# A change to a kernel

A Trainium2 kernel in raw Bass. Each change is traced through the code before it is run; then its result is given, and at the end why.

## The inputs

From the reference program:

~~~python
kernel_name = 'mk_macaron_d1_jaxref_r8_19b785'
_drawn_inputs = setup_inputs
def setup_inputs(seed: int=0):
    np.random.seed(seed)
    _w = jnp.asarray
    def _L0_attn_setup():
        import jax, jax.numpy as jnp
        from jax import lax
        import numpy as np
        D_MODEL, D_INNER, D_STATE, D_CONV, DT_RANK = (128, 256, 16, 4, 64)
        B, L = (2, 128)
        key = jax.random.key(seed)
        ks = jax.random.split(key, 10)
        s = lambda *sh: 1.0 / np.sqrt(sh[0])
        return {'x': jax.random.normal(ks[0], (B, L, D_MODEL), jnp.float32), 'W_in': jax.random.normal(ks[1], (D_MODEL, 2 * D_INNER), jnp.float32) * s(D_MODEL), 'conv_w': jax.random.normal(ks[2], (D_INNER, D_CONV), jnp.float32) * s(D_CONV), 'conv_b': jax.random.normal(ks[3], (D_INNER,), jnp.float32) * 0.1, 'W_x': jax.random.normal(ks[4], (D_INNER, DT_RANK + 2 * D_STATE), jnp.float32) * s(D_INNER), 'W_dt': jax.random.normal(ks[5], (DT_RANK, D_INNER), jnp.float32) * s(DT_RANK), 'b_dt': jax.random.uniform(ks[6], (D_INNER,), jnp.float32, -4.0, -2.0), 'A_log': jnp.log(jnp.broadcast_to(jnp.arange(1, D_STATE + 1, dtype=jnp.float32), (D_INNER, D_STATE))), 'D_param': jnp.ones((D_INNER,), jnp.float32), 'W_out': jax.random.normal(ks[7], (D_INNER, D_MODEL), jnp.float32) * s(D_INNER)}
    _L0_attn_in = _L0_attn_setup()
    def _L0_ffn_setup():
        import jax, jax.numpy as jnp
        import numpy as np
        B, S, H = (2, 128, 128)
        E, F = (8, 512)
        GATE_TEMP = 0.1
        key = jax.random.key(seed)
        ks = jax.random.split(key, 6)
        s_h = 1.0 / np.sqrt(H)
        s_f = 1.0 / np.sqrt(F)
        return {'hidden_states': jax.random.normal(ks[0], (B, S, H), dtype=jnp.float32), 'w_router': jax.random.normal(ks[1], (H, E), dtype=jnp.float32) * s_h, 'w_gating': jax.random.normal(ks[2], (H, E), dtype=jnp.float32) * s_h, 'w_gate': jax.random.normal(ks[3], (E, H, F), dtype=jnp.float32) * s_h, 'w_up': jax.random.normal(ks[4], (E, H, F), dtype=jnp.float32) * s_h, 'w_down': jax.random.normal(ks[5], (E, F, H), dtype=jnp.float32) * s_f}
    _L0_ffn_in = _L0_ffn_setup()
    _d = {'L0_attn_x': _L0_attn_in['x'], 'L0_attn_W_in': _L0_attn_in['W_in'], 'L0_attn_conv_w': _L0_attn_in['conv_w'], 'L0_attn_conv_b': _L0_attn_in['conv_b'], 'L0_attn_W_x': _L0_attn_in['W_x'], 'L0_attn_W_dt': _L0_attn_in['W_dt'], 'L0_attn_b_dt': _L0_attn_in['b_dt'], 'L0_attn_A_log': _L0_attn_in['A_log'], 'L0_attn_D_param': _L0_attn_in['D_param'], 'L0_attn_W_out': _L0_attn_in['W_out'], 'L0_ffn_w_router': _L0_ffn_in['w_router'], 'L0_ffn_w_gating': _L0_ffn_in['w_gating'], 'L0_ffn_w_gate': _L0_ffn_in['w_gate'], 'L0_ffn_w_up': _L0_ffn_in['w_up'], 'L0_ffn_w_down': _L0_ffn_in['w_down']}
    _x0 = _d['L0_attn_x']
    _d['L0_attn_x'] = jax.random.normal(jax.random.fold_in(jax.random.key(seed), 1), (4, 1024, 128), dtype=_x0.dtype)
    del _x0
    return _d
def setup_inputs(seed=0):
    import zlib
    import numpy as np
    out = dict(_drawn_inputs(seed))
    spreads = {'L0_attn_D_param': (1.0, 0.2)}
    factors = {}
    for name, (base, spread) in spreads.items():
        noise = np.random.default_rng([zlib.crc32(name.encode()), seed]).standard_normal(out[name].shape)
        drawn = base * np.exp(spread * noise) if base else spread * noise
        out[name] = jnp.asarray(drawn.astype(out[name].dtype))
    for name, factor in factors.items():
        out[name] = (out[name] * factor).astype(out[name].dtype)
    return out
~~~

## The kernel

This version passes the check below. Parts that the changes do not touch are left out, as marked.

~~~python
from contextlib import ExitStack
import numpy as np
import concourse.bass as bass
from concourse import mybir
ALU = mybir.AluOpType
ACT = mybir.ActivationFunctionType
AX = mybir.AxisListType
F32 = mybir.dt.float32
F32R = mybir.dt.float32r
P = 128
T = 512
NT = 8
SUB = T // P
E = 8
FC = 4
SLOTS = E * FC
NS = 16
RT = 64
LAG = 2
NH = LAG + 2
XR = 5
NA = 3
NG = 2
NB = 5 - NG
EPS_LN = 1e-5
EPS_CW = 1e-9
ORDER = [(0, 0), (0, 1), (0, 2), (0, 3), (1, 0), (0, 4), (1, 1), (0, 5), (1, 2), (0, 6), (1, 3), (0, 7), (1, 4), (1, 5), (1, 6), (1, 7)]
NPOS = len(ORDER)
POSITION = {kt: p for p, kt in enumerate(ORDER)}
PREP = 8
LOADR = 7
LATE = 24
LEAD = 1.6
HELD = 3.4
BURST = 2
def timetable():
    steps = []
    clock = {"pe": 0.0, "v": 0.0, "a": 0.0, "p": 0.0}
    free = [(0.0, b, None) for b in range(NB)]
    def step(*what, after=0.0, **work):
        steps.append(what)
        for e, c in work.items():
            clock[e] = after = max(clock[e], after) + c
        return after
    def give(b, sem, value, at):
        free.append((at, b, (sem, value)))
        free.sort(key=lambda f: f[0])
    def until(at):
        while clock["pe"] < at:
            yield
    def take(kept=0):
        while len(free) <= kept or free[kept][0] > clock["pe"]:
            yield
        return free.pop(0)[1:]
    ln = {"lock": False}
    xn = {"by": None, "lock": False}
    rm = {"by": None, "lock": False}
    x1, x2, ready, scanned = {}, {}, {}, {}
    acc_done, prepared = set(), set()
# ... lines 60 to 66 left out
        at = step("ln_stats", q, b, what, v=2.2, p=1.1)
# ... lines 68 to 71 left out
        at = step("ln_x", q, b, xn["by"], after=at, v=.2, a=1.3)
        ln["lock"] = False
        yield from until(at + 0.7)
        bk = yield from take()
        at = step("ln_t", q, bk, pe=.6)
# ... lines 77 to 79 left out
    def prep(p):
        kind, t = ORDER[p]
        q, b, at = yield from norm(t % XR, ("x", t) if kind == 0 else ("x2", t))
        at = step("p_xf", p, q, b, after=at, a=.6)
        give(b, "a_xf", p + 1, at)
        yield
        split = step("p_xh", p, after=at, a=.62, p=1.3)
        yield from until(at)
        bk = yield from take()
        at = step("p_logits", p, bk, pe=1.5)
        yield "logits"
        at = step("p_max", p, bk[0], after=at, v=.5)
        give(bk[0], "v_sub", p + 1, at)
        yield
        at = step("p_exp", p, after=at, a=.5)
        yield
        at = step("p_norm", p, after=at, v=.6)
# ... lines 97 to 101 left out
        at = step("p_split", p, v=.4)
        yield from until(at + 1.0)
        bk = yield from take()
        at = step("p_ct", p, bk, pe=.6)
        yield
        at = step("p_cwt", p, bk[0], after=at, a=.6)
        give(bk[0], "a_cwt", p + 1, at)
        yield from until(max(at, split))
    def scale_x(g):
        bk = yield from take()
        at = step("xc", g, bk, pe=.23, v=.7)
        give(bk[0], "v_xcf", g + 1, at)
        yield
        at = step("xc_split", g, after=at, a=.62, p=1.3)
        yield from until(at)
    def tail(p):
        kind, t = ORDER[p]
        while xn["lock"]:
            yield
        xn["lock"] = True
        at = step("acc", p, xn["by"], after=clock["pe"], a=.6)
        acc_done.add(p)
        yield from until(at)
        bk = yield from take()
        at = step("acc_t", p, bk, pe=.6)
        xn["by"] = ("m_tz", p + 1)
        xn["lock"] = False
        yield
        at = step("acc_add", p, bk[0], after=at, v=.7)
        give(bk[0], "v_x1", p + 1, at)
        if kind == 0:
            x1[t] = at
# ... lines 134 to 136 left out
        q, b, at = yield from norm(t % XR, ("x1", t))
# ... lines 138 to 140 left out
        at = step("b_xn", t, q, b, rm["by"], after=at, a=.6, v=.8)
# ... lines 142 to 157 left out
        bk = yield from take(1)
        at = step("b_x", t, bk, pe=1.4, a=.9, v=.9)
# ... lines 160 to 168 left out
        at = step("b_soft", t, after=at, a=4.8)
        yield
        at = step("b_dx", t, after=at, p=4.2)
        yield from until(at)
        at = step("b_y", t, after=at, a=1.3)
# ... lines 174 to 178 left out
    def decay(m):
        at = step("s_da", m, a=2.6 + 1.45 * BURST)
        for k in range(BURST):
            decay_at[m + k] = at
        decayed[0] = m + BURST
    def scans(t):
        def enter(n):
            bk = yield from take()
            at = step("s_b", t, n, bk, pe=.23, v=1.21)
            give(bk[0], "v_db", t * NS + n + 1, at)
# ... lines 189 to 212 left out
        at = step("s_yz", t, v=1.25)
# ... lines 214 to 216 left out
        at = step("s_split", t, rm["by"], after=at, a=1.3, p=2.6)
        rm["lock"] = True
        yield from until(at + 1.5)
        bk = yield from take()
        at = step("s_out", t, bk, pe=4.5)
# ... lines 222 to 224 left out
        at = step("s_add", t, bk[0], after=at, v=.7)
        give(bk[0], "v_x2", t + 1, at)
        x2[t] = at
    def run(gen):
        for _ in gen:
            clock["pe"] += .2
    streams = {}
    begun = {"before": 0, "scans": 0, "closing": 0}
    def advance(k):
        if k not in streams:
            return None
        w = next(streams[k], "end")
        if w == "end":
            del streams[k]
        return w
    def mamba_streams():
        t = begun["closing"]
        if "closing" not in streams and t < NT and t in scanned:
            streams["closing"] = closing(t)
            begun["closing"] += 1
        t = begun["scans"]
        if "scans" not in streams and t < NT and t in ready and ready[t] < clock["pe"]:
            streams["scans"] = scans(t)
            begun["scans"] += 1
        t = begun["before"]
        if "before" not in streams and t < NT and t in x1 and t <= begun["scans"]:
            streams["before"] = before(t)
            begun["before"] += 1
    def side(but=None):
        mamba_streams()
        for k in ("tail", "x", "prep", "closing", "before"):
            if k != but:
                advance(k)
        fill(clock["pe"] + LEAD + 1.0)
    def fill(at):
        while clock["v"] + 1.0 < at:
            mamba_streams()
            if not advance("scans"):
                break
    def finish(k):
        while k in streams:
            advance(k)
            if k in streams:
                side(k)
                clock["pe"] += .3
# ... lines 270 to 276 left out
        at = step("first_g", i, pe=.7)
        sil_at[i] = step("silu", i, after=at, a=.6)
    run(opening)
    run(scale_x(0))
    total = NPOS * SLOTS
    nd = 0
    for i in range(total):
# ... lines 284 to 292 left out
        while nd <= i - LAG:
            if nd % SLOTS == 0 and nd:
                while nd // SLOTS - 1 not in acc_done:
                    side()
                    clock["pe"] += .3
            step("down", nd, pe=.86)
# ... lines 299 to 301 left out
        if p == 0:
# ... lines 303 to 312 left out
        if r % 4 == 2:
            finish("x")
        if r % 4 == 0 and i // 4 + 1 < NPOS * E:
            if r // 4 == E - 1:
                finish("prep")
            streams["x"] = scale_x(i // 4 + 1)
# ... lines 319 to 333 left out
    def __init__(self, engine):
        self.engine, self.passed = engine, {}
    def wait_ge(self, sem, value):
        if self.passed.get(id(sem), 0) < value:
            self.passed[id(sem)] = value
            self.engine.wait_ge(sem, value)
def macaron_program(nc, x, W_in, conv_w, conv_b, W_x, W_dt, b_dt, A_log, D_param, W_out,
# ... lines 341 to 344 left out
    with ExitStack() as ctx:
        def sb(name, shape, dt=F32):
            return ctx.enter_context(nc.sbuf_tensor(name, shape, dt))
        WG = sb("WG", [P, 2, E, T], F32R)
        WU = sb("WU", [P, 2, E, T], F32R)
        WD = sb("WD", [P, E, FC, P])
        WI = sb("WI", [P, 2, T], F32R)
        WX = sb("WX", [P, 2, 2, 96], F32R)
        WT = sb("WT", [P, 2, 256], F32R)
        WO = sb("WO", [P, 2, 2, P], F32R)
        WR = sb("WR", [P, 16])
        CON = sb("CON", [P, P + NS * 2 + E])
        SEL = sb("SEL", [P, NS * 2 + E], F32R)
# ... lines 358 to 363 left out
        XT = sb("XT", [P, XR, SUB, P])
        XN = sb("XN", [P, SUB, P])
        XF = sb("XF", [P, 2, T])
        XH = sb("XH", [P, 2, 2, T], F32R)
        XC = sb("XC", [P, 2, 2, T], F32R)
        XCF = sb("XCF", [P, T])
        CW = sb("CW", [P, 2, T], F32R)
        HB = sb("HB", [P, NH, T])
# ... lines 372 to 379 left out
        pq = sb("pq", [P, SUB, E])
        sm = sb("sm", [P, SUB])
        cwhl = sb("cwhl", [P, SUB, 2, E])
        RM = sb("RM", [P, 4, T], F32R)
        DTI = RM[:, 3, :]
        BC = sb("BC", [P, 2, T], F32R)
        XS = sb("XS", [P, 2, 2, T + 4])
        HT = sb("HT", [P, 2, 3])
        SZ = sb("SZ", [P, 2, 2, T])
        Y = sb("Y", [P, 2, 2, T])
        DX = sb("DX", [P, 2, 2, T])
        DA = sb("DA", [P, NA, 2, T])
        HS = sb("HS", [P, 3, 2, T])
        car = sb("car", [P, 2, NS])
        PS = ctx.enter_context(nc.psum_tensor("PS", [P, 8, T], F32))
        ident = CON[:, 0:P]
        S = {}
        for n in ("c_small c_con o_x init sel_s w_hi w_lo dv "
                  "m_g m_u m_dn m_tr m_lg m_ct m_cb m_tz m_win m_wx m_wt m_b m_c m_wo "
                  "a_sil a_cwh a_acc a_xn a_xf a_xh a_exp a_cwt a_neg a_rmh a_win a_tap a_yc a_ych a_dbl a_abs a_relu a_sexp a_soft a_yd a_da a_yh "
                  "v_h v_xcf v_cwl v_ve v_nm v_sub v_norm v_cw v_x1 v_mset v_rm v_halo v_cv v_bc v_db v_sc v_hc v_yz v_x2 "
                  "p_cwl p_rs p_xl p_ycl p_dt p_dx p_y p_yl").split():
            S[n] = ctx.enter_context(nc.semaphore(n))
        for t in range(NT):
            S[f"c_x{t}"] = ctx.enter_context(nc.semaphore(f"c_x{t}"))
        for e in range(E):
            for k in "gud":
                S[f"c_w{k}{e}"] = ctx.enter_context(nc.semaphore(f"c_w{k}{e}"))
        NCON, NSMALL = 3, 13
        def f32(ap):
            return ap.bitcast(F32)
        def bank(b):
            return PS[:, NG + 3 + b, :]
# ... lines 413 to 416 left out
        def stage(e, k):
            return (HS[:, 0, k, :], HS[:, 1, k, :], HS[:, 2, k, :], DX[:, 1, k, :])[e % 4]
        def gate(i):
            return PS[:, i % NG, :]
        def up(i):
            return PS[:, NG + i % 2, :]
        def wait_low(eng, g):
            if g:
                eng.wait_ge(S["p_cwl"], g)
            else:
                eng.wait_ge(S["v_cwl"], 1)
        def wait_count(eng, at):
            if at is not None:
                eng.wait_ge(S[at[0]], at[1])
        def wait_x(eng, what):
            kind, t = what
            if kind == "x":
                eng.wait_ge(S[f"c_x{t}"], 16)
            elif kind == "x1":
                eng.wait_ge(S["v_x1"], POSITION[0, t] + 1)
            else:
                eng.wait_ge(S["v_x2"], t + 1)
        block = ctx.enter_context(nc.Block())
        @block.sync
        def _(sy):
            wt = Waits(sy)
            def w_load(e):
                if e >= 4:
                    wt.wait_ge(S["w_lo"], 2 * (e - 4) + 1)
                sy.dma_start(stage(e, 0), w_gate[e]).then_inc(S[f"c_wg{e}"], 16)
                if e >= 4:
                    wt.wait_ge(S["w_lo"], 2 * (e - 4) + 2)
                sy.dma_start(stage(e, 1), w_up[e]).then_inc(S[f"c_wu{e}"], 16)
                sy.dma_start(WD[:, e, :, :], w_down[e].rearrange("(c p) n -> p c n", p=P)).then_inc(S[f"c_wd{e}"], 16)
            sy.dma_start(XT[:, 0, :, :], xf[0]).then_inc(S["c_x0"], 16)
            sy.dma_start(CON[:, :], const).then_inc(S["c_con"], 16)
            sy.dma_start(WR[:, 0:E], w_router).then_inc(S["c_con"], 16)
            sy.dma_start(WR[:, E:2 * E], w_gating).then_inc(S["c_con"], 16)
            for e in range(4):
                w_load(e)
            nout = 0
            for s in steps:
                if s[0] == "w_load":
                    w_load(s[1])
                elif s[0] == "small_load":
# ... lines 462 to 467 left out
                    for dst, v in ((cb_t, conv_b), (bdt_t, b_dt), (d_t, D_param)):
                        for k in range(2):
                            sy.dma_start(dst[:, k:k + 1], v.rearrange("(k p o) -> k p o", p=P, o=1)[k]).then_inc(S["c_small"], 16)
                elif s[0] == "x_load":
                    t = s[1]
                    if t >= XR:
                        wt.wait_ge(S["o_x"], 16 * (t - XR + 1))
                    sy.dma_start(XT[:, t % XR, :, :], xf[t]).then_inc(S[f"c_x{t}"], 16)
                elif s[0] == "acc_add" and ORDER[s[1]][0] == 1:
# ... lines 477 to 484 left out
        def _(pe):
            wt = Waits(pe)
            def three(o, w, m, sem, first=True, last=True):
                pe.matmul(o, w[0], m[0], start=first, stop=False)
                pe.matmul(o, w[0], m[1], start=False, stop=False)
                z = pe.matmul(o, w[1], m[0], start=False, stop=last)
                if sem:
                    z.then_inc(S[sem], 1)
            for s in steps:
# ... lines 494 to 502 left out
                elif k == "p_logits":
# ... lines 504 to 506 left out
                    for j in range(SUB):
                        z = pe.matmul(bank(b)[:, j * 16:j * 16 + 16], XF[:, p % 2, j * P:(j + 1) * P], WR[:, :],
                                      start=True, stop=True)
                    z.then_inc(S["m_lg"], 1)
                elif k == "p_ct":
                    _, p, (b, at) = s
                    wait_count(wt, at)
                    wt.wait_ge(S["v_cw"], p + 1)
                    for j in range(SUB):
                        z = pe.transpose(bank(b)[0:16, j * P:(j + 1) * P], cwhl[:, j, :, :].rearrange("p g e -> p (g e)"), ident)
                    z.then_inc(S["m_ct"], 1)
                elif k == "xc":
                    _, g, (b, at) = s
                    p, e = divmod(g, E)
                    wait_count(wt, at)
                    wt.wait_ge(S["a_cwt"], p + 1)
                    wt.wait_ge(S["sel_s"], 1)
                    pe.matmul(bank(b), SEL[:, 2 * NS + e:2 * NS + e + 1].broadcast_to([P, P]), CW[:, p % 2, :],
                              start=True, stop=True).then_inc(S["m_cb"], 1)
# ... lines 526 to 536 left out
                elif k == "first":
# ... lines 538 to 540 left out
                    g = p * E + e
                    wt.wait_ge(S["w_lo"], 2 * e + 2)
                    wt.wait_ge(S["a_cwh"], g + 1)
                    wait_low(wt, g)
                    if i >= 2:
                        wt.wait_ge(S["v_h"], i - 1)
                    cols = slice(c * P, (c + 1) * P)
                    three(up(i), (WU[:, 0, e, cols], WU[:, 1, e, cols]), (XC[:, g % 2, 0, :], XC[:, g % 2, 1, :]), "m_u")
                elif k == "down":
# ... lines 550 to 552 left out
                    if r == 0 and p:
                        wt.wait_ge(S["a_acc"], p)
                    wt.wait_ge(S[f"c_wd{e}"], 16)
                    wt.wait_ge(S["v_h"], i + 1)
                    pe.matmul(PS[:, NG + 2, :], WD[:, e, c, :], HB[:, i % NH, :], start=r == 0, stop=r == SLOTS - 1).then_inc(S["m_dn"], 1)
                elif k == "acc_t":
                    _, p, (b, at) = s
                    wait_count(wt, at)
                    wt.wait_ge(S["a_acc"], p + 1)
                    for j in range(SUB):
                        z = pe.transpose(bank(b)[:, j * P:(j + 1) * P], XN[:, j, :], ident)
                    z.then_inc(S["m_tz"], 1)
                elif k == "b_in":
                    _, t, j, (b, at) = s
# ... lines 567 to 609 left out
        def _(v):
            wt = Waits(v)
            v.memset(mhalf[:, :], -0.5).then_inc(S["init"], 1)
            v.memset(f32(BC[0:64, :, :]), 0.0).then_inc(S["init"], 1)
            v.memset(f32(CW[:, :, :]), 0.0).then_inc(S["init"], 1)
            dv = 0
            def own(z):
                nonlocal dv
                z.then_inc(S["dv"], 1)
                dv += 1
            for s in steps:
# ... lines 621 to 634 left out
                    v.tensor_scalar(ve[:, :], mv[:, :, 1], EPS_LN, None, ALU.add).then_inc(S["v_ve"], 1)
# ... lines 636 to 665 left out
                elif k == "p_cw":
                    wt.wait_ge(S["dv"], dv)
                    own(v.reciprocal(sm[:, :], sm[:, :]))
                    wt.wait_ge(S["dv"], dv)
                    own(v.tensor_tensor(pq[:, :, :], pq[:, :, :], sm[:, :].unsqueeze(2).broadcast_to([P, SUB, E]), ALU.mult))
                elif k == "p_split":
                    p = s[1]
                    wt.wait_ge(S["dv"], dv)
                    if p:
                        wt.wait_ge(S["m_ct"], p)
                    own(v.tensor_copy(cwhl[:, :, 0, :].bitcast(F32R), pq[:, :, :]))
                    wt.wait_ge(S["dv"], dv)
                    v.tensor_tensor(cwhl[:, :, 1, :].bitcast(F32R), pq[:, :, :], cwhl[:, :, 0, :], ALU.subtract).then_inc(S["v_cw"], 1)
                elif k == "xc":
                    _, g, (b, at) = s
                    wt.wait_ge(S["m_cb"], g + 1)
                    wt.wait_ge(S["a_xf"], g // E + 1)
                    if g:
                        wt.wait_ge(S["a_cwh"], g)
                        wait_low(wt, g - 1)
                    v.tensor_tensor(XCF[:, :], bank(b), XF[:, g // E % 2, :], ALU.mult).then_inc(S["v_xcf"], 1)
                elif k == "xc_split" and s[1] == 0:
                    wt.wait_ge(S["a_cwh"], 1)
                    wt.wait_ge(S["v_xcf"], 1)
                    v.tensor_tensor(XC[:, 0, 1, :], XCF[:, :], f32(XC[:, 0, 0, :]), ALU.subtract).then_inc(S["v_cwl"], 1)
                elif k == "first":
                    i = s[1]
                    H = HB[:, i % NH, :]
                    wt.wait_ge(S["a_sil"], i + 1)
                    wt.wait_ge(S["m_u"], i + 1)
                    v.tensor_tensor(H, up(i), H, ALU.mult).then_inc(S["v_h"], 1)
                elif k == "acc_add":
                    _, p, b = s
                    X = XT[:, ORDER[p][1] % XR, :, :].rearrange("p j d -> p (j d)")
                    wt.wait_ge(S["m_tz"], p + 1)
                    v.tensor_tensor(X, X, bank(b), ALU.add).then_inc(S["v_x1"], 1)
                elif k == "w_split":
                    e = s[1]
                    for kk, W in enumerate((WG, WU)):
                        wt.wait_ge(S["w_hi"], 2 * e + kk + 1)
                        wt.wait_ge(S[f"c_w{'gu'[kk]}{e}"], 16)
                        v.tensor_tensor(W[:, 1, e, :], stage(e, kk), f32(W[:, 0, e, :]), ALU.subtract).then_inc(S["w_lo"], 1)
                elif k == "sel":
                    wt.wait_ge(S["c_con"], 16 * NCON)
                    v.tensor_copy(SEL[:, :], CON[:, P:P + 2 * NS + E]).then_inc(S["sel_s"], 1)
                elif k == "set":
                    kk = s[1]
                    wt.wait_ge(S["c_small"], 16 * NSMALL)
                    if kk < 4:
                        hi, lo, src = ((WI[:, 0, :], WI[:, 1, :], stI), (WX[:, :, 0, :], WX[:, :, 1, :], stX),
# ... lines 716 to 721 left out
                        v.tensor_scalar(aneg[:, :, :], aneg[:, :, :], -1.0, None, ALU.mult).then_inc(S["v_mset"], 1)
# ... lines 723 to 727 left out
                    v.tensor_tensor(RM[:, 1, :], bank(b), f32(RM[:, 0, :]), ALU.subtract).then_inc(S["v_rm"], 1)
# ... lines 729 to 734 left out
                        v.tensor_copy(xs[:, :, 0:3], HT[:, :, :]).then_inc(S["v_halo"], 1)
# ... lines 736 to 739 left out
                    v.tensor_copy(HT[:, :, :], XS[:, t % 2, :, T:T + 3]).then_inc(S["v_halo"], 1)
# ... lines 741 to 754 left out
                    v.tensor_tensor(bc[96:128, :], bank(b)[64:96, :], f32(bc[64:96, :]), ALU.subtract).then_inc(S["v_bc"], 1)
# ... lines 756 to 764 left out
                elif k == "s_scan":
# ... lines 766 to 771 left out
                    H = HS[:, m % 3, j, :]
                    v.tensor_tensor_scan(H, DA[:, m % NA, j, :], H, car[:, j, n:n + 1] if t % 2 else 0.0,
                                         ALU.mult, ALU.add).then_inc(S["v_sc"], 1)
                elif k == "s_hc":
                    _, t, n, b = s
                    m = t * NS + n
                    H = HS[:, m % 3, :, :]
# ... lines 779 to 783 left out
                    v.tensor_tensor(H, bank(b).unsqueeze(1).broadcast_to([P, 2, T]), H, ALU.mult).then_inc(S["v_hc"], 1)
# ... lines 785 to 789 left out
                    v.tensor_tensor(y, y, SZ[:, t % 2, :, :], ALU.mult).then_inc(S["v_yz"], 1)
                elif k == "s_add":
                    _, t, b = s
                    X = XT[:, t % XR, :, :].rearrange("p j d -> p (j d)")
                    wt.wait_ge(S["m_wo"], t + 1)
                    v.tensor_tensor(X, X, bank(b), ALU.add).then_inc(S["v_x2"], 1)
        @block.scalar
        def _(a):
            wt = Waits(a)
            for s in steps:
# ... lines 800 to 812 left out
                elif k == "p_xf":
                    _, p, q, b = s
                    wt.wait_ge(S["m_tr"], q + 1)
                    if p >= 2:
                        wt.wait_ge(S["v_xcf"], (p - 1) * E)
                        wt.wait_ge(S["p_xl"], p - 1)
                    a.activation(XF[:, p % 2, :], bank(b), ACT.Copy).then_inc(S["a_xf"], 1)
                elif k == "p_xh":
                    p = s[1]
                    wt.wait_ge(S["a_xf"], p + 1)
                    if p >= 2:
                        wt.wait_ge(S["m_g"], (p - 1) * SLOTS)
                    a.activation(XH[:, p % 2, 0, :], XF[:, p % 2, :], ACT.Copy).then_inc(S["a_xh"], 1)
                elif k == "p_exp":
                    p = s[1]
                    wt.wait_ge(S["v_sub"], p + 1)
                    a.activation(lg[:, :, 0, :], lg[:, :, 0, :], ACT.Exp)
                    a.activation(lg[:, :, 1, :], lg[:, :, 1, :], ACT.Exp, scale=10.0).then_inc(S["a_exp"], 1)
                elif k == "p_cwt":
                    _, p, b = s
                    wt.wait_ge(S["m_ct"], p + 1)
                    wt.wait_ge(S["init"], 3)
                    if p >= 2:
                        wt.wait_ge(S["m_cb"], (p - 1) * E)
                    a.activation(CW[0:16, p % 2, :], bank(b)[0:16, :], ACT.Copy).then_inc(S["a_cwt"], 1)
                elif k == "xc_split":
                    g = s[1]
                    wt.wait_ge(S["v_xcf"], g + 1)
                    if g >= 2:
                        wt.wait_ge(S["m_u"], (g - 1) * FC)
                    a.activation(XC[:, g % 2, 0, :], XCF[:, :], ACT.Copy).then_inc(S["a_cwh"], 1)
                elif k == "silu":
                    i = s[1]
                    if i >= NH:
                        wt.wait_ge(S["m_dn"], i - NH + 1)
                    wt.wait_ge(S["m_g"], i + 1)
                    a.activation(HB[:, i % NH, :], gate(i), ACT.Silu).then_inc(S["a_sil"], 1)
                elif k == "acc":
                    _, p, at = s
                    wt.wait_ge(S["m_dn"], (p + 1) * SLOTS)
                    wait_count(wt, at)
                    a.activation(XN[:, :, :].rearrange("p j d -> p (j d)"), PS[:, NG + 2, :], ACT.Copy).then_inc(S["a_acc"], 1)
                elif k == "set" and s[1] == 4:
                    wt.wait_ge(S["c_small"], 16 * NSMALL)
                    a.activation(aneg[:, :, :], aneg[:, :, :], ACT.Exp).then_inc(S["a_neg"], 1)
                elif k == "b_xn":
# ... lines 859 to 933 left out
        def _(gp):
            wt = Waits(gp)
            for s in steps:
                k = s[0]
                if k == "ln_stats":
                    _, q, b, what = s
                    wt.wait_ge(S["v_ve"], q + 1)
                    wt.wait_ge(S["init"], 3)
                    if q:
                        wt.wait_ge(S["a_xn"], q)
                    gp.tensor_tensor(rs[:, :], ve[:, :], mhalf[:, :], ALU.pow).then_inc(S["p_rs"], 1)
                elif k == "p_xh":
                    p = s[1]
                    wt.wait_ge(S["a_xh"], p + 1)
                    gp.tensor_tensor(XH[:, p % 2, 1, :], XF[:, p % 2, :], f32(XH[:, p % 2, 0, :]), ALU.subtract).then_inc(S["p_xl"], 1)
                elif k == "xc_split":
                    g = s[1]
                    if g:
                        wt.wait_ge(S["a_cwh"], g + 1)
                        if g >= 2:
                            wt.wait_ge(S["m_u"], (g - 1) * FC)
                        gp.tensor_tensor(XC[:, g % 2, 1, :], XCF[:, :], f32(XC[:, g % 2, 0, :]), ALU.subtract).then_inc(S["p_cwl"], 1)
# ... lines 956 to 958 left out
                    gp.tensor_tensor(RM[:, 2 * j + 1, :], Y[:, t % 2, j, :], f32(RM[:, 2 * j, :]), ALU.subtract).then_inc(S["p_ycl"], 1)
# ... lines 960 to 964 left out
                    gp.tensor_tensor(dt, dt, DX[:, t % 2, :, :], ALU.add).then_inc(S["p_dt"], 1)
                    wt.wait_ge(S["p_dt"], t + 1)
                    gp.tensor_tensor(DX[:, t % 2, :, :], XS[:, t % 2, :, 3:3 + T], Y[:, t % 2, :, :], ALU.mult).then_inc(S["p_dx"], 1)
# ... lines 968 to 976 left out
                    gp.tensor_tensor(y, y, HS[:, m % 3, :, :], ALU.add).then_inc(S["p_y"], 1)
# ... lines 978 to 981 left out
                        gp.tensor_tensor(RM[:, 2 * j + 1, :], Y[:, t % 2, j, :], f32(RM[:, 2 * j, :]), ALU.subtract).then_inc(S["p_yl"], 1)
_INS = ['L0_attn_x', 'L0_attn_W_in', 'L0_attn_conv_w', 'L0_attn_conv_b', 'L0_attn_W_x', 'L0_attn_W_dt', 'L0_attn_b_dt',
        'L0_attn_A_log', 'L0_attn_D_param', 'L0_attn_W_out', 'L0_ffn_w_router', 'L0_ffn_w_gating', 'L0_ffn_w_gate',
        'L0_ffn_w_up', 'L0_ffn_w_down']
def _constants():
    c = np.zeros((P, P + 2 * NS + E), np.float32)
    c[:, :P] = np.eye(P)
    for n in range(2 * NS):
        c[64 + n, P + n] = 1.0
        c[96 + n, P + n] = 1.0
    for e in range(E):
        c[e, P + 2 * NS + e] = 1.0
        c[E + e, P + 2 * NS + e] = 1.0
    return c
def kernel(**inputs):
    import concourse.bacc as _bacc
    from concourse.bass_utils import run_bass_kernel_spmd as _run
    nc = _bacc.Bacc("TRN2", target_bir_lowering=False, num_devices=1)
    arrays, args = {}, []
    for name in _INS:
        a = np.ascontiguousarray(inputs[name])
        arrays[f"in_{name}_dram"] = a
        args.append(nc.dram_tensor(f"in_{name}_dram", a.shape, mybir.dt.from_np(a.dtype), kind="ExternalInput").ap())
    c = _constants()
    arrays["in_const_dram"] = c
    args.append(nc.dram_tensor("in_const_dram", c.shape, F32, kind="ExternalInput").ap())
    args.append(nc.dram_tensor("out_0_dram", (4, 1024, P), F32, kind="ExternalOutput").ap())
    macaron_program(nc, *args)
    r = _run(nc, [arrays], core_ids=[0])
    return r.results[0]["out_0_dram"]
~~~

## The check

Each version is built for the chip and then run in the instruction-level simulator with its race detector on. The run must end, and the outputs must be finite and agree with the reference within bounds. A version can fail by a data race, a semaphore race, a deadlock, NaN or inf, wrong values, a read of memory that it has not written, or a refusal by the build. The simulator fills memory that was never written with NaN and refuses most reads of bytes that still belong to an earlier tile.

## Change 1, to the kernel above

~~~diff
--- before.py
+++ after.py
@@ -21,7 +21,8 @@
 XR = 5
 NA = 3
 NG = 2
-NB = 5 - NG
+NB = 4 - NG
+CR = 4
 EPS_LN = 1e-5
 EPS_CW = 1e-9
 ORDER = [(0, 0), (0, 1), (0, 2), (0, 3), (1, 0), (0, 4), (1, 1), (0, 5), (1, 2), (0, 6), (1, 3), (0, 7), (1, 4), (1, 5), (1, 6), (1, 7)]
@@ -83,7 +84,7 @@
         at = step("p_xf", p, q, b, after=at, a=.6)
         give(b, "a_xf", p + 1, at)
         yield
-        split = step("p_xh", p, after=at, a=.62, p=1.3)
+        step("p_xh", p, after=at, a=.62, p=1.3)
         yield from until(at)
         bk = yield from take()
         at = step("p_logits", p, bk, pe=1.5)
@@ -99,33 +100,14 @@
         yield
         step("p_cw", p, v=.4)
         yield
-        at = step("p_split", p, v=.4)
+        step("p_ct", p, v=.2)
+    def tail(p):
+        kind, t = ORDER[p]
+        at = step("acc", p * E + E - 1, v=.7, p=1.4)
+        acc_done.add(p)
         yield from until(at + 1.0)
         bk = yield from take()
-        at = step("p_ct", p, bk, pe=.6)
-        yield
-        at = step("p_cwt", p, bk[0], after=at, a=.6)
-        give(bk[0], "a_cwt", p + 1, at)
-        yield from until(max(at, split))
-    def scale_x(g):
-        bk = yield from take()
-        at = step("xc", g, bk, pe=.23, v=.7)
-        give(bk[0], "v_xcf", g + 1, at)
-        yield
-        at = step("xc_split", g, after=at, a=.62, p=1.3)
-        yield from until(at)
-    def tail(p):
-        kind, t = ORDER[p]
-        while xn["lock"]:
-            yield
-        xn["lock"] = True
-        at = step("acc", p, xn["by"], after=clock["pe"], a=.6)
-        acc_done.add(p)
-        yield from until(at)
-        bk = yield from take()
         at = step("acc_t", p, bk, pe=.6)
-        xn["by"] = ("m_tz", p + 1)
-        xn["lock"] = False
         yield
         at = step("acc_add", p, bk[0], after=at, v=.7)
         give(bk[0], "v_x1", p + 1, at)
@@ -252,7 +234,7 @@
             begun["before"] += 1
     def side(but=None):
         mamba_streams()
-        for k in ("tail", "x", "prep", "closing", "before"):
+        for k in ("tail", "prep", "closing", "before"):
             if k != but:
                 advance(k)
         fill(clock["pe"] + LEAD + 1.0)
@@ -277,7 +259,6 @@
         at = step("first_g", i, pe=.7)
         sil_at[i] = step("silu", i, after=at, a=.6)
     run(opening)
-    run(scale_x(0))
     total = NPOS * SLOTS
     nd = 0
     for i in range(total):
@@ -290,15 +271,13 @@
         fill(sil_at[i])
         step("first", i, pe=.7)
         clock["v"] = max(clock["v"], clock["pe"], sil_at[i]) + .7
-        while nd <= i - LAG:
-            if nd % SLOTS == 0 and nd:
-                while nd // SLOTS - 1 not in acc_done:
-                    side()
-                    clock["pe"] += .3
-            step("down", nd, pe=.86)
+        if i >= LAG:
+            step("down", i - LAG, pe=.86)
             nd += 1
             if nd % SLOTS == 0:
                 streams["tail"] = tail(nd // SLOTS - 1)
+            elif nd % FC == 0:
+                step("acc", nd // FC - 1, after=clock["pe"], v=.7, p=1.4)
         if p == 0:
             if r % 4 == 0 and r // 4 + 1 < E:
                 step("w_split", r // 4 + 1, a=1.3, v=1.4)
@@ -310,12 +289,8 @@
                 step("set", (r - 21) // 2, v=1.4)
         if r == LOADR and p + 1 < NPOS and ORDER[p + 1][0] == 0:
             step("x_load", ORDER[p + 1][1])
-        if r % 4 == 2:
-            finish("x")
-        if r % 4 == 0 and i // 4 + 1 < NPOS * E:
-            if r // 4 == E - 1:
-                finish("prep")
-            streams["x"] = scale_x(i // 4 + 1)
+        if r == SLOTS - 3:
+            finish("prep")
         if p + 1 < NPOS and r >= PREP and p + 1 not in prepared:
             kind, t = ORDER[p + 1]
             if kind == 1 and r == LATE:
@@ -353,8 +328,8 @@
         WT = sb("WT", [P, 2, 256], F32R)
         WO = sb("WO", [P, 2, 2, P], F32R)
         WR = sb("WR", [P, 16])
-        CON = sb("CON", [P, P + NS * 2 + E])
-        SEL = sb("SEL", [P, NS * 2 + E], F32R)
+        CON = sb("CON", [P, P + NS * 2])
+        SEL = sb("SEL", [P, NS * 2], F32R)
         cw_t = sb("cw_t", [P, 2, 4])
         cb_t = sb("cb_t", [P, 2])
         bdt_t = sb("bdt_t", [P, 2])
@@ -365,9 +340,9 @@
         XN = sb("XN", [P, SUB, P])
         XF = sb("XF", [P, 2, T])
         XH = sb("XH", [P, 2, 2, T], F32R)
-        XC = sb("XC", [P, 2, 2, T], F32R)
-        XCF = sb("XCF", [P, T])
-        CW = sb("CW", [P, 2, T], F32R)
+        CWB = sb("CWB", [P, CR, T])
+        YE = sb("YE", [P, 2, T])
+        ACC = sb("ACC", [P, T])
         HB = sb("HB", [P, NH, T])
         nm = sb("nm", [P, SUB])
         stats = sb("stats", [P, SUB, 6])
@@ -379,7 +354,8 @@
         zz = sb("zz", [P, SUB, 2])
         pq = sb("pq", [P, SUB, E])
         sm = sb("sm", [P, SUB])
-        cwhl = sb("cwhl", [P, SUB, 2, E])
+        cwt = sb("cwt", [P, SUB * E])
+        CWD = nc.dram_tensor("CWD", [2, E, T], F32).ap()
         RM = sb("RM", [P, 4, T], F32R)
         DTI = RM[:, 3, :]
         BC = sb("BC", [P, 2, T], F32R)
@@ -394,11 +370,11 @@
         PS = ctx.enter_context(nc.psum_tensor("PS", [P, 8, T], F32))
         ident = CON[:, 0:P]
         S = {}
-        for n in ("c_small c_con o_x init sel_s w_hi w_lo dv "
-                  "m_g m_u m_dn m_tr m_lg m_ct m_cb m_tz m_win m_wx m_wt m_b m_c m_wo "
-                  "a_sil a_cwh a_acc a_xn a_xf a_xh a_exp a_cwt a_neg a_rmh a_win a_tap a_yc a_ych a_dbl a_abs a_relu a_sexp a_soft a_yd a_da a_yh "
-                  "v_h v_xcf v_cwl v_ve v_nm v_sub v_norm v_cw v_x1 v_mset v_rm v_halo v_cv v_bc v_db v_sc v_hc v_yz v_x2 "
-                  "p_cwl p_rs p_xl p_ycl p_dt p_dx p_y p_yl").split():
+        for n in ("c_small c_con c_cwd c_cwb o_x init sel_s w_hi w_lo dv "
+                  "m_g m_u m_dn m_tr m_lg m_tz m_win m_wx m_wt m_b m_c m_wo "
+                  "a_sil a_xn a_xf a_xh a_exp a_neg a_rmh a_win a_tap a_yc a_ych a_dbl a_abs a_relu a_sexp a_soft a_yd a_da a_yh "
+                  "v_h v_ve v_nm v_sub v_norm v_cw v_ye v_x1 v_mset v_rm v_halo v_cv v_bc v_db v_sc v_hc v_yz v_x2 "
+                  "p_acc p_rs p_xl p_ycl p_dt p_dx p_y p_yl").split():
             S[n] = ctx.enter_context(nc.semaphore(n))
         for t in range(NT):
             S[f"c_x{t}"] = ctx.enter_context(nc.semaphore(f"c_x{t}"))
@@ -409,7 +385,7 @@
         def f32(ap):
             return ap.bitcast(F32)
         def bank(b):
-            return PS[:, NG + 3 + b, :]
+            return PS[:, NG + 4 + b, :]
         stI = DA[:, 0, 0, :]
         stX = DA[:, 0, 1, 0:192].rearrange("p (k n) -> p k n", k=2)
         stT = DA[:, 0, 1, 192:448]
@@ -420,11 +396,8 @@
             return PS[:, i % NG, :]
         def up(i):
             return PS[:, NG + i % 2, :]
-        def wait_low(eng, g):
-            if g:
-                eng.wait_ge(S["p_cwl"], g)
-            else:
-                eng.wait_ge(S["v_cwl"], 1)
+        def expert(g):
+            return PS[:, NG + 2 + g % 2, :]
         def wait_count(eng, at):
             if at is not None:
                 eng.wait_ge(S[at[0]], at[1])
@@ -448,6 +421,11 @@
                     wt.wait_ge(S["w_lo"], 2 * (e - 4) + 2)
                 sy.dma_start(stage(e, 1), w_up[e]).then_inc(S[f"c_wu{e}"], 16)
                 sy.dma_start(WD[:, e, :, :], w_down[e].rearrange("(c p) n -> p c n", p=P)).then_inc(S[f"c_wd{e}"], 16)
+            def cw_load(g):
+                p, e = divmod(g, E)
+                if g >= CR:
+                    wt.wait_ge(S["v_ye"], g - CR + 1)
+                sy.dma_start(CWB[:, g % CR, :], CWD[p % 2, e:e + 1, :].broadcast_to([P, T])).then_inc(S["c_cwb"], 16)
             sy.dma_start(XT[:, 0, :, :], xf[0]).then_inc(S["c_x0"], 16)
             sy.dma_start(CON[:, :], const).then_inc(S["c_con"], 16)
             sy.dma_start(WR[:, 0:E], w_router).then_inc(S["c_con"], 16)
@@ -468,6 +446,17 @@
                     for dst, v in ((cb_t, conv_b), (bdt_t, b_dt), (d_t, D_param)):
                         for k in range(2):
                             sy.dma_start(dst[:, k:k + 1], v.rearrange("(k p o) -> k p o", p=P, o=1)[k]).then_inc(S["c_small"], 16)
+                elif s[0] == "p_ct":
+                    p = s[1]
+                    if p >= 2:
+                        wt.wait_ge(S["c_cwb"], 16 * (p - 1) * E)
+                    wt.wait_ge(S["v_cw"], p + 1)
+                    for q in range(SUB):
+                        sy.dma_start(CWD[p % 2].rearrange("e (j q f) -> q j e f", j=SUB, q=SUB)[q],
+                                     cwt[q * 32:(q + 1) * 32, :]).then_inc(S["c_cwd"], 16)
+                    wt.wait_ge(S["c_cwd"], 16 * SUB * (p + 1))
+                    for e in range(E):
+                        cw_load(p * E + e)
                 elif s[0] == "x_load":
                     t = s[1]
                     if t >= XR:
@@ -508,21 +497,6 @@
                         z = pe.matmul(bank(b)[:, j * 16:j * 16 + 16], XF[:, p % 2, j * P:(j + 1) * P], WR[:, :],
                                       start=True, stop=True)
                     z.then_inc(S["m_lg"], 1)
-                elif k == "p_ct":
-                    _, p, (b, at) = s
-                    wait_count(wt, at)
-                    wt.wait_ge(S["v_cw"], p + 1)
-                    for j in range(SUB):
-                        z = pe.transpose(bank(b)[0:16, j * P:(j + 1) * P], cwhl[:, j, :, :].rearrange("p g e -> p (g e)"), ident)
-                    z.then_inc(S["m_ct"], 1)
-                elif k == "xc":
-                    _, g, (b, at) = s
-                    p, e = divmod(g, E)
-                    wait_count(wt, at)
-                    wt.wait_ge(S["a_cwt"], p + 1)
-                    wt.wait_ge(S["sel_s"], 1)
-                    pe.matmul(bank(b), SEL[:, 2 * NS + e:2 * NS + e + 1].broadcast_to([P, P]), CW[:, p % 2, :],
-                              start=True, stop=True).then_inc(S["m_cb"], 1)
                 elif k == "first_g":
                     i = s[1]
                     p, r = divmod(i, SLOTS)
@@ -538,29 +512,29 @@
                     i = s[1]
                     p, r = divmod(i, SLOTS)
                     e, c = divmod(r, FC)
-                    g = p * E + e
                     wt.wait_ge(S["w_lo"], 2 * e + 2)
-                    wt.wait_ge(S["a_cwh"], g + 1)
-                    wait_low(wt, g)
+                    wt.wait_ge(S["a_xh"], p + 1)
+                    wt.wait_ge(S["p_xl"], p + 1)
                     if i >= 2:
                         wt.wait_ge(S["v_h"], i - 1)
                     cols = slice(c * P, (c + 1) * P)
-                    three(up(i), (WU[:, 0, e, cols], WU[:, 1, e, cols]), (XC[:, g % 2, 0, :], XC[:, g % 2, 1, :]), "m_u")
+                    three(up(i), (WU[:, 0, e, cols], WU[:, 1, e, cols]), (XH[:, p % 2, 0, :], XH[:, p % 2, 1, :]), "m_u")
                 elif k == "down":
                     i = s[1]
                     p, r = divmod(i, SLOTS)
                     e, c = divmod(r, FC)
-                    if r == 0 and p:
-                        wt.wait_ge(S["a_acc"], p)
+                    g = p * E + e
+                    if c == 0 and g >= 2:
+                        wt.wait_ge(S["v_ye"], g - 1)
                     wt.wait_ge(S[f"c_wd{e}"], 16)
                     wt.wait_ge(S["v_h"], i + 1)
-                    pe.matmul(PS[:, NG + 2, :], WD[:, e, c, :], HB[:, i % NH, :], start=r == 0, stop=r == SLOTS - 1).then_inc(S["m_dn"], 1)
+                    pe.matmul(expert(g), WD[:, e, c, :], HB[:, i % NH, :], start=c == 0, stop=c == FC - 1).then_inc(S["m_dn"], 1)
                 elif k == "acc_t":
                     _, p, (b, at) = s
                     wait_count(wt, at)
-                    wt.wait_ge(S["a_acc"], p + 1)
+                    wt.wait_ge(S["p_acc"], (E - 1) * (p + 1))
                     for j in range(SUB):
-                        z = pe.transpose(bank(b)[:, j * P:(j + 1) * P], XN[:, j, :], ident)
+                        z = pe.transpose(bank(b)[:, j * P:(j + 1) * P], ACC[:, j * P:(j + 1) * P], ident)
                     z.then_inc(S["m_tz"], 1)
                 elif k == "b_in":
                     _, t, j, (b, at) = s
@@ -611,7 +585,6 @@
             wt = Waits(v)
             v.memset(mhalf[:, :], -0.5).then_inc(S["init"], 1)
             v.memset(f32(BC[0:64, :, :]), 0.0).then_inc(S["init"], 1)
-            v.memset(f32(CW[:, :, :]), 0.0).then_inc(S["init"], 1)
             dv = 0
             def own(z):
                 nonlocal dv
@@ -668,26 +641,27 @@
                     own(v.reciprocal(sm[:, :], sm[:, :]))
                     wt.wait_ge(S["dv"], dv)
                     own(v.tensor_tensor(pq[:, :, :], pq[:, :, :], sm[:, :].unsqueeze(2).broadcast_to([P, SUB, E]), ALU.mult))
-                elif k == "p_split":
+                elif k == "p_ct":
                     p = s[1]
                     wt.wait_ge(S["dv"], dv)
                     if p:
-                        wt.wait_ge(S["m_ct"], p)
-                    own(v.tensor_copy(cwhl[:, :, 0, :].bitcast(F32R), pq[:, :, :]))
-                    wt.wait_ge(S["dv"], dv)
-                    v.tensor_tensor(cwhl[:, :, 1, :].bitcast(F32R), pq[:, :, :], cwhl[:, :, 0, :], ALU.subtract).then_inc(S["v_cw"], 1)
-                elif k == "xc":
-                    _, g, (b, at) = s
-                    wt.wait_ge(S["m_cb"], g + 1)
-                    wt.wait_ge(S["a_xf"], g // E + 1)
-                    if g:
-                        wt.wait_ge(S["a_cwh"], g)
-                        wait_low(wt, g - 1)
-                    v.tensor_tensor(XCF[:, :], bank(b), XF[:, g // E % 2, :], ALU.mult).then_inc(S["v_xcf"], 1)
-                elif k == "xc_split" and s[1] == 0:
-                    wt.wait_ge(S["a_cwh"], 1)
-                    wt.wait_ge(S["v_xcf"], 1)
-                    v.tensor_tensor(XC[:, 0, 1, :], XCF[:, :], f32(XC[:, 0, 0, :]), ALU.subtract).then_inc(S["v_cwl"], 1)
+                        wt.wait_ge(S["c_cwd"], 16 * SUB * p)
+                    v.transpose(cwt[:, :], pq[:, :, :].rearrange("p j e -> p (j e)")).then_inc(S["v_cw"], 1)
+                elif k == "acc":
+                    g = s[1]
+                    p, e = divmod(g, E)
+                    wt.wait_ge(S["m_dn"], FC * (g + 1))
+                    wt.wait_ge(S["c_cwb"], 16 * (g + 1))
+                    if e == 0:
+                        if p:
+                            wt.wait_ge(S["m_tz"], p)
+                        y = ACC[:, :]
+                    else:
+                        n = p * (E - 1) + e - 1
+                        if n >= 2:
+                            wt.wait_ge(S["p_acc"], n - 1)
+                        y = YE[:, n % 2, :]
+                    v.tensor_tensor(y, expert(g), CWB[:, g % CR, :], ALU.mult).then_inc(S["v_ye"], 1)
                 elif k == "first":
                     i = s[1]
                     H = HB[:, i % NH, :]
@@ -707,7 +681,7 @@
                         v.tensor_tensor(W[:, 1, e, :], stage(e, kk), f32(W[:, 0, e, :]), ALU.subtract).then_inc(S["w_lo"], 1)
                 elif k == "sel":
                     wt.wait_ge(S["c_con"], 16 * NCON)
-                    v.tensor_copy(SEL[:, :], CON[:, P:P + 2 * NS + E]).then_inc(S["sel_s"], 1)
+                    v.tensor_copy(SEL[:, :], CON[:, P:P + 2 * NS]).then_inc(S["sel_s"], 1)
                 elif k == "set":
                     kk = s[1]
                     wt.wait_ge(S["c_small"], 16 * NSMALL)
@@ -814,44 +788,26 @@
                     _, p, q, b = s
                     wt.wait_ge(S["m_tr"], q + 1)
                     if p >= 2:
-                        wt.wait_ge(S["v_xcf"], (p - 1) * E)
+                        wt.wait_ge(S["m_lg"], p - 1)
                         wt.wait_ge(S["p_xl"], p - 1)
                     a.activation(XF[:, p % 2, :], bank(b), ACT.Copy).then_inc(S["a_xf"], 1)
                 elif k == "p_xh":
                     p = s[1]
                     wt.wait_ge(S["a_xf"], p + 1)
                     if p >= 2:
-                        wt.wait_ge(S["m_g"], (p - 1) * SLOTS)
+                        wt.wait_ge(S["m_u"], (p - 1) * SLOTS)
                     a.activation(XH[:, p % 2, 0, :], XF[:, p % 2, :], ACT.Copy).then_inc(S["a_xh"], 1)
                 elif k == "p_exp":
                     p = s[1]
                     wt.wait_ge(S["v_sub"], p + 1)
                     a.activation(lg[:, :, 0, :], lg[:, :, 0, :], ACT.Exp)
                     a.activation(lg[:, :, 1, :], lg[:, :, 1, :], ACT.Exp, scale=10.0).then_inc(S["a_exp"], 1)
-                elif k == "p_cwt":
-                    _, p, b = s
-                    wt.wait_ge(S["m_ct"], p + 1)
-                    wt.wait_ge(S["init"], 3)
-                    if p >= 2:
-                        wt.wait_ge(S["m_cb"], (p - 1) * E)
-                    a.activation(CW[0:16, p % 2, :], bank(b)[0:16, :], ACT.Copy).then_inc(S["a_cwt"], 1)
-                elif k == "xc_split":
-                    g = s[1]
-                    wt.wait_ge(S["v_xcf"], g + 1)
-                    if g >= 2:
-                        wt.wait_ge(S["m_u"], (g - 1) * FC)
-                    a.activation(XC[:, g % 2, 0, :], XCF[:, :], ACT.Copy).then_inc(S["a_cwh"], 1)
                 elif k == "silu":
                     i = s[1]
                     if i >= NH:
                         wt.wait_ge(S["m_dn"], i - NH + 1)
                     wt.wait_ge(S["m_g"], i + 1)
                     a.activation(HB[:, i % NH, :], gate(i), ACT.Silu).then_inc(S["a_sil"], 1)
-                elif k == "acc":
-                    _, p, at = s
-                    wt.wait_ge(S["m_dn"], (p + 1) * SLOTS)
-                    wait_count(wt, at)
-                    a.activation(XN[:, :, :].rearrange("p j d -> p (j d)"), PS[:, NG + 2, :], ACT.Copy).then_inc(S["a_acc"], 1)
                 elif k == "set" and s[1] == 4:
                     wt.wait_ge(S["c_small"], 16 * NSMALL)
                     a.activation(aneg[:, :, :], aneg[:, :, :], ACT.Exp).then_inc(S["a_neg"], 1)
@@ -938,7 +894,7 @@
                 if k == "ln_stats":
                     _, q, b, what = s
                     wt.wait_ge(S["v_ve"], q + 1)
-                    wt.wait_ge(S["init"], 3)
+                    wt.wait_ge(S["init"], 2)
                     if q:
                         wt.wait_ge(S["a_xn"], q)
                     gp.tensor_tensor(rs[:, :], ve[:, :], mhalf[:, :], ALU.pow).then_inc(S["p_rs"], 1)
@@ -946,13 +902,15 @@
                     p = s[1]
                     wt.wait_ge(S["a_xh"], p + 1)
                     gp.tensor_tensor(XH[:, p % 2, 1, :], XF[:, p % 2, :], f32(XH[:, p % 2, 0, :]), ALU.subtract).then_inc(S["p_xl"], 1)
-                elif k == "xc_split":
+                elif k == "acc":
                     g = s[1]
-                    if g:
-                        wt.wait_ge(S["a_cwh"], g + 1)
-                        if g >= 2:
-                            wt.wait_ge(S["m_u"], (g - 1) * FC)
-                        gp.tensor_tensor(XC[:, g % 2, 1, :], XCF[:, :], f32(XC[:, g % 2, 0, :]), ALU.subtract).then_inc(S["p_cwl"], 1)
+                    e = g % E
+                    if e:
+                        wt.wait_ge(S["v_ye"], g + 1)
+                        n = g // E * (E - 1) + e - 1
+                        if n:
+                            wt.wait_ge(S["p_acc"], n)
+                        gp.tensor_tensor(ACC[:, :], ACC[:, :], YE[:, n % 2, :], ALU.add).then_inc(S["p_acc"], 1)
                 elif k == "b_silu":
                     _, t, j = s
                     wt.wait_ge(S["a_ych"], 2 * t + j + 1)
@@ -984,14 +942,11 @@
         'L0_attn_A_log', 'L0_attn_D_param', 'L0_attn_W_out', 'L0_ffn_w_router', 'L0_ffn_w_gating', 'L0_ffn_w_gate',
         'L0_ffn_w_up', 'L0_ffn_w_down']
 def _constants():
-    c = np.zeros((P, P + 2 * NS + E), np.float32)
+    c = np.zeros((P, P + 2 * NS), np.float32)
     c[:, :P] = np.eye(P)
     for n in range(2 * NS):
         c[64 + n, P + n] = 1.0
         c[96 + n, P + n] = 1.0
-    for e in range(E):
-        c[e, P + 2 * NS + e] = 1.0
-        c[E + e, P + 2 * NS + e] = 1.0
     return c
 def kernel(**inputs):
     import concourse.bacc as _bacc
~~~

### Trace

1. Diff in order.
- `NB = 4 - NG` gives 2; `CR = 4` is new.
- `prep`: `p_split`, the PE `p_ct` and `p_cwt` go; a bankless `p_ct` step is added.
- `scale_x`, its stream and `finish("x")` go. `tail` loses the `xn` lock.
- Loop: one `down` per trip for i >= 2, and an `acc` step after every fourth.
- CON and SEL lose E columns. XC, XCF, CW and cwhl go. CWB [128,4,512], YE, ACC, cwt and the DRAM tensor CWD [2,8,512] come.
- Semaphores added: c_cwd, c_cwb, v_ye, p_acc. Removed: m_ct, m_cb, a_cwh, a_acc, a_cwt, v_xcf, v_cwl, p_cwl.
- PSUM: `bank(b)` is 6..7, `expert(g)` is 4..5.
- Sync: `cw_load` and `p_ct`. PE: `first` reads XH, `down` accumulates per expert, `acc_t` reads ACC. Vector: transpose and `acc`. Scalar: XF and XH waits. GpSimd: `acc`.

2. Space and banks. Per partition, 8192+2048+4096+256+64 = 14656 bytes go (XC, XCF, CW, cwhl, CON/SEL columns). 8192+4096+2048+128 = 14464 come, so the total falls. PSUM has gate 0..1, up 2..3, expert 4..5 and two rotating banks, which is eight. `take(1)` needs two free banks out of two and can be met when both are idle. Some holders sit in left-out parts of `before`.

3. Does the transpose give the right layout? The Trainium skill says a Vector transpose works in independent 32x32 blocks. So cwt[32q + 8j + e, f] = pq[32q + f, j, e]. Token 128j + 32q + f matches `"e (j q f) -> q j e f"` with f = 32. Partition 8j+e against dims (j, e) is the same element order, 32x32 against 4x8x32. Whether the DMA builder accepts unequal ranks is not printed; the counts agree at 1024. The arithmetic closes.

4. Is CWD ready before it is read? Four stores add 64 to c_cwd. `wt.wait_ge(S["c_cwd"], 16 * SUB * (p + 1))` waits for all of them before the first `cw_load`: 64 at p=0, 128 at p=1, 1024 at p=15. No later store is in flight then, so the full count cannot be met otherwise. cwt reuse waits on `16 * SUB * p`, also a full count. Closed.

5. CWB slots. `cw_load(4)` waits v_ye >= 1, so slot 0 has been used by acc 0; `cw_load(7)` waits v_ye >= 4. Reuse of the bytes is ordered.

6. Does c_cwb identify the load? At p=0, sync issues `cw_load(0)` to `cw_load(3)` with no wait between them; all four increment the single c_cwb. Vector `acc` 0 waits `16 * (g + 1)` = 16 and reads CWB slot 0. With four loads in flight, 16 can be made of parts of several loads. The Trainium skill says that a DMA's 16 is a sum of increments from engines that finish independently, that completion is not FIFO per issuing engine, and that two DMAs in flight on one semaphore let such a wait pass before the earlier one has landed. It asks for one semaphore per in-flight slot. Nothing else orders load 0 before acc 0: `wt.wait_ge(S["m_dn"], FC * (g + 1))` concerns PE only.

7. Is there a throttle that leaves only one load out? The v_ye wait keeps up to four outstanding. At acc 4 the wait is 80, while load 5 may be issued once v_ye >= 2, which is before acc 4. At g=127 no later load remains, so that last wait is a full count. Sync's `16 * (p - 1) * E` before overwriting CWD has the same flaw: at p=2 it wants 128 with loads 8..15 also issued. The older loads of x and of the experts' weights use separate semaphores, such as c_x{t} and c_wg{e}, unlike c_cwb. This stays open as a fault.

8. Can sync's in-order `cw_load` block a weight load? `cw_load(7)` at p=0 holds sync until v_ye >= 4, meaning acc 3. Acc 3 is stepped after down 15, at i=17. Vector's `w_split(5)` is stepped at i=16, before it, and waits on c_wg5. If `step("w_load", 5)` follows p_ct 0 in the step list, sync waits on acc 3, Vector waits on sync, and all stop. The steps that place `w_load` are left out, so this is possible and not shown. It would come after acc 0.

9. Expert accumulation. `down` starts at c=0 and stops at c=3. For g=2 it waits v_ye >= 1, so bank 4 has been read by acc 0. Acc with e=0 writes ACC after m_tz >= p. Since `acc_t` waits p_acc 7(p+1), the earlier adds are finished too. For e=1 at p=0, n=0 uses YE 0; n=2 waits p_acc >= 1, so YE 0 has been read. GpSimd waits v_ye >= g+1 and p_acc >= n. At g=127, n=111 and the final count is 112 = 7*16. Closed. GpSimd touches SBUF only.

10. Reuse of XF and XH. XF p waits m_lg >= p-1 and p_xl >= p-1, covering the remaining readers of p-2. XH waits m_u >= 32(p-1), and `first` for each i follows its gate matmul on PE, whose matmuls the Trainium skill says complete in order. `first` itself waits a_xh and p_xl. Closed.

11. Init count. Two memsets remain, and GpSimd waits for 2; the scalar wait for 3 went with `p_cwt`. Moving the combine weight from the up projection's input to after the down projection keeps the result, since both projections and the product with the gate are linear in it. Closed.

12. Weighing. The c_cwb wait is met by different increments on every schedule with loads in flight, and is reached at acc 0. The possible sync/Vector standstill at i=16 comes later and hangs on an unseen position. The rank mismatch of the CWD store is a lesser doubt. The forecast is a semaphore race on c_cwb.

Verdict before the run: it fails with a semaphore race (chance of passing: 9 in 100).

### Result

The version failed with a semaphore race.

~~~text
SemaphoreRace: DVE (I-6684) waits for semaphore $103 c_cwb >= 16, which can be met by SP (I-74) (incremented it to 16) and also by SP (I-77) (incremented it to 64): on hardware the wait may pass after either.
~~~

## Trying a fix

Steps 6 and 7 found this fault: DVE I-6684 is acc 0 wanting `c_cwb` >= 16, while SP I-74 and I-77 are consistent with loads 0 and 3, whose 64 includes all four. Each CWB slot needs its own count. Step 8's blocking load order, likely a standstill, is mended too.

~~~diff
--- before.py
+++ after.py
@@ -371,5 +371,5 @@
         ident = CON[:, 0:P]
         S = {}
-        for n in ("c_small c_con c_cwd c_cwb o_x init sel_s w_hi w_lo dv "
+        for n in ("c_small c_con c_cwd o_x init sel_s w_hi w_lo dv "
                   "m_g m_u m_dn m_tr m_lg m_tz m_win m_wx m_wt m_b m_c m_wo "
                   "a_sil a_xn a_xf a_xh a_exp a_neg a_rmh a_win a_tap a_yc a_ych a_dbl a_abs a_relu a_sexp a_soft a_yd a_da a_yh "
@@ -379,4 +379,6 @@
         for t in range(NT):
             S[f"c_x{t}"] = ctx.enter_context(nc.semaphore(f"c_x{t}"))
+        for k in range(CR):
+            S[f"c_cwb{k}"] = ctx.enter_context(nc.semaphore(f"c_cwb{k}"))
         for e in range(E):
             for k in "gud":
@@ -426,5 +428,13 @@
                 if g >= CR:
                     wt.wait_ge(S["v_ye"], g - CR + 1)
-                sy.dma_start(CWB[:, g % CR, :], CWD[p % 2, e:e + 1, :].broadcast_to([P, T])).then_inc(S["c_cwb"], 16)
+                sy.dma_start(CWB[:, g % CR, :], CWD[p % 2, e:e + 1, :].broadcast_to([P, T])).then_inc(S[f"c_cwb{g % CR}"], 16)
+            cw_next = 0
+            cw_made = 0
+            cw_used = 0
+            def cw_run(end):
+                nonlocal cw_next
+                while cw_next < end:
+                    cw_load(cw_next)
+                    cw_next += 1
             sy.dma_start(XT[:, 0, :, :], xf[0]).then_inc(S["c_x0"], 16)
             sy.dma_start(CON[:, :], const).then_inc(S["c_con"], 16)
@@ -450,5 +460,5 @@
                     p = s[1]
                     if p >= 2:
-                        wt.wait_ge(S["c_cwb"], 16 * (p - 1) * E)
+                        wt.wait_ge(S["v_ye"], (p - 1) * E)
                     wt.wait_ge(S["v_cw"], p + 1)
                     for q in range(SUB):
@@ -456,6 +466,9 @@
                                      cwt[q * 32:(q + 1) * 32, :]).then_inc(S["c_cwd"], 16)
                     wt.wait_ge(S["c_cwd"], 16 * SUB * (p + 1))
-                    for e in range(E):
-                        cw_load(p * E + e)
+                    cw_made = (p + 1) * E
+                    cw_run(min(cw_made, cw_used + CR))
+                elif s[0] == "acc":
+                    cw_used = s[1] + 1
+                    cw_run(min(cw_made, cw_used + CR))
                 elif s[0] == "x_load":
                     t = s[1]
@@ -652,5 +665,5 @@
                     p, e = divmod(g, E)
                     wt.wait_ge(S["m_dn"], FC * (g + 1))
-                    wt.wait_ge(S["c_cwb"], 16 * (g + 1))
+                    wt.wait_ge(S[f"c_cwb{g % CR}"], 16 * (g // CR + 1))
                     if e == 0:
                         if p:
~~~

Load g+4 waits for acc g, so each slot's semaphore has one load in flight and acc waits for its full count. The CWD overwrite waits on v_ye, hence on finished loads. Sync now issues a load only after the acc step it depends on, which removes step 8's cycle. Three more semaphores fit. The unequal-rank CWD store, hidden bank holders and hidden schedule lines remain the doubts. Chance of passing: 80 in 100.

The patched version passed the check.

The pass confirms that per-slot counts, the `v_ye` wait before CWD reuse and the moved loads work together; no chip ran it. The slot semaphores cure the race. The four-deep ring stays. Issuing each load from 4 on only after the `acc` step it waits on answers a guess about left-out `w_load` steps and was not tested alone. Loads 4 to 7 go to `acc` steps, later in sync's order; a load of a later position may still be issued at its `p_ct` step. No other printed shared count needs mending.

## Why change 1 failed

The deciding rule is from the Trainium skill's page "DMA: Bandwidth & Descriptors": where two DMAs in flight share one semaphore, a wait that can be met by increments of the one it does not count does not show that the other has landed, because a 16 is a sum of engine completions and completion is not FIFO per issuing engine; one semaphore per in-flight slot cures it.

Before the change the combine weights came through PE, counted by `m_cb`, and no DMA ring fed them.

On a chip. A chip is exposed too: that page records stale reads from this pattern. The `m_dn` wait may hide it in timing, but orders nothing; not run.

The trace in hindsight. Steps 6 and 7 decided it, with the right cause and counts.

Step 12's "standstill at i=16" names a later stop than the first one. `x_load` 1, at i=7, follows `p_ct` 0 in the step list, so Vector already stops at `ln_stats` 1, i=8, before `acc` 1 at i=9, while sync holds at `cw_load(5)` for `v_ye` >= 2.

Neither run shows that stop for the failing version. The patched version issues each load from 4 on only after the `acc` step it waits on, and its pass shows no such stop there.

Step 3's doubt about the CWD store's unequal ranks is settled for the build, since the patched version keeps that store and passes.

To carry over. When a change streams DMA loads through a ring of slots, check whether a consumer's wait can be met by increments of a load that it does not count. Such an increment is safe when it is ordered after the wait, or after the increments that the wait counts. One semaphore per slot, with reissue ordered after the consumer's full-count wait, gives that order and keeps several loads in flight. Loads that share one semaphore are also safe when the wait is for the full count of all of them, as with `c_cwd`.
